# A change to a kernel

A Trainium2 kernel in raw Bass. Each change is traced through the code before it is run; then its result is given, and at the end why.

## The inputs

The reference program's inputs, by name, type and shape:

~~~text
x: float32 [4, 512, 128]
ctx_1024: float32 [4, 32, 128]
L0_attn_ln1_w: float32 [128]
L0_attn_ln2_w: float32 [128]
L0_attn_Wq: float32 [128, 128]
L0_attn_Wk: float32 [128, 128]
L0_attn_Wv: float32 [128, 128]
L0_attn_Wg: float32 [128, 128]
L0_attn_Wo: float32 [128, 128]
L0_attn_gamma: float32 [16]
L0_attn_gn_w: float32 [128]
L0_attn_gn_b: float32 [128]
L0_attn_gate_w: float32 [352, 128]
L0_attn_up_w: float32 [352, 128]
L0_attn_down_w: float32 [128, 352]
L0_xattn_W_q: float32 [128, 128]
L0_xattn_W_k: float32 [128, 128]
L0_xattn_W_v: float32 [128, 128]
L0_xattn_W_o: float32 [128, 128]
L0_ffn_Wr: float32 [128, 8]
L0_ffn_br: float32 [8]
L0_ffn_W1: float32 [8, 128, 512]
L0_ffn_b1: float32 [8, 512]
L0_ffn_W2: float32 [8, 512, 128]
L0_ffn_b2: float32 [8, 128]
L0_ffn_gamma: float32 [128]
L0_ffn_beta: float32 [128]
L0_ffn_token_mask: int32 [4, 256]
~~~

## The kernel

This version passes the check below. Parts that the changes do not touch are left out, as marked.

~~~python
from contextlib import ExitStack
import numpy as np
import concourse.bass as bass
from concourse import mybir
F32 = mybir.dt.float32
BF16 = mybir.dt.bfloat16
I32 = mybir.dt.int32
ALU = mybir.AluOpType
ACT = mybir.ActivationFunctionType
AX = mybir.AxisListType.X
P = 128
NB, T, D = 4, 512, 128
N = NB * T
NT = N // P
TB = T // P
H = 16
DH = D // H
HG = 4
# ... lines 19 to 24 stand in the diff
FB = FF // P
CAP = (N * 5 // 4 + NE - 1) // NE
CH = [128, 128, CAP - 256]
SLOT_A, SLOT_B = 32, CAP // 32
FAR = 4096
BITS = 30
ROUNDS = BITS // 2
PV = 32 + HJ
# ... lines 33 to 40 stand in the diff
    _at += _n
NCONST = _at
W1COLS = {n: (i * 128, 128) for i, n in enumerate(["q", "k", "v", "g", "o"])}
W2COLS = {}
_at = 0
for _name, _n in [("gate", INNER), ("up", INNER), ("down", 3 * 128), ("xq", 128), ("xk", 128), ("xv", 128),
                  ("xo", 128), ("ctx", NB * KC), ("ctxrep", NB * HJ * KC), ("router", NE)]:
    W2COLS[_name] = (_at, _n)
    _at += _n
# ... lines 50 to 60 stand in the diff
        jobs.append((key, sem, value))
    job(("ck",), "ck_ready", 1)
    for b in range(NB):
        job(("cv", b), "cv_ready", b + 1)
# ... lines 65 to 86 stand in the diff
        if b < NB:
            for m in range(3):
                job(("ga", b, m), "silu_ready", 3 * b + m + 1)
# ... lines 90 to 125 left out
def decoder_layer(nc, x, consts, bits, w1, w2, vecs, ew1, ew2, out):
    ctx = ExitStack()
    with ctx:
        def sb(name, shape, dt=F32):
            return ctx.enter_context(nc.sbuf_tensor(name, shape, dt))
        sems = {}
        def sem(name):
            if name not in sems:
                sems[name] = ctx.enter_context(nc.semaphore(name))
            return sems[name]
        ring = [ctx.enter_context(nc.psum_tensor(f"ring{i}", [P, 512], F32)) for i in range(6)]
        ybank = [ctx.enter_context(nc.psum_tensor(f"ybank{i}", [P, 512], F32)) for i in range(2)]
        jobs = plan_psum()
        seq = {key: n for n, (key, _, _) in enumerate(jobs)}
        def bank(key):
            return ring[seq[key] % 6]
        def room(pe, key):
            n = seq[key] - 6
            if n >= 0:
                pe.wait_ge(sem(jobs[n][1]), jobs[n][2])
        bank_full = [sem(f"bank_full{i}") for i in range(6)]
        def filled(eng, key):
            eng.wait_ge(bank_full[seq[key] % 6], seq[key] // 6 + 1)
# ... lines 149 to 151 left out
        Hb = sb("Hb", [P, NT, D])
        HT = sb("HT", [P, N])
        QT = sb("QT", [P, N])
        BIG = sb("BIG", [P, HJ * N])
# ... lines 156 to 168 stand in the diff
        W1 = sb("W1", [P, 5 * 128])
# ... lines 170 to 176 stand in the diff
        stats = sb("stats", [P, NT, 6])
        rstd = sb("rstd", [P, NT])
# ... lines 179 to 184 stand in the diff
        ATT = V
        X3 = GT[:].rearrange("p (t d) -> p t d", d=D)
        OT = M
# ... lines 188 to 194 left out
        def const(name, a=0, n=None):
            at, width = CONST[name]
            return C[:, at + a:at + a + (width if n is None else n)]
        def wa(name, a=0, n=None):
            at, width = W1COLS[name]
            return W1[:, at + a:at + a + (width if n is None else n)]
        def wb(name, a=0, n=None):
            at, width = W2COLS[name]
            return W2[:, at + a:at + a + (width if n is None else n)]
        def vec(name, a=0, n=None):
            at, width = VEC[name]
            return VC[:, at + a:at + a + (width if n is None else n)]
        def tiles(b):
            return slice(TB * b, TB * b + TB)
        def toks(b):
            return slice(T * b, T * b + T)
# ... lines 211 to 217 stand in the diff
        RB = PB[:, 0:2, :].rearrange("p s c -> p (s c)")
        logits = RB[:, 0:128].rearrange("p (t e) -> p t e", e=NE)
        rtmp = RB[:, 128:256].rearrange("p (t e) -> p t e", e=NE)
# ... lines 221 to 233 left out
        posT = PB[:, 3, 0:128]
        posI = PB[:, 3, 128:256].bitcast(I32)
        posA = PB[:, 3, 256:384]
# ... lines 237 to 243 stand in the diff
        key_te = PB[:, 4, 0:128].rearrange("p (t e) -> p t e", e=NE)
        X3F = V
        idx = sb("idx", [P, NE, 3], I32)
        XE = QT[:, 0:9 * (D + NE)].rearrange("p (s c d) -> p s c d", s=3, d=D + NE)
        XET = QT[:, 9 * (D + NE):9 * (D + NE) + 2 * CAP].rearrange("p (s c) -> p s c", s=2)
        H1A = [M[:, 0:FB * CAP].rearrange("p (f c) -> p f c", f=FB),
               QD[:, 0:FB * CAP].rearrange("p (f c) -> p f c", f=FB)]
# ... lines 251 to 256 stand in the diff
            sp.dma_start(C[:], consts).then_inc(sem("in_const"), 16)
            xv = x.rearrange("(t p) d -> p t d", p=P)
            for b in range(NB):
                sp.dma_start(X[:, tiles(b), :], xv[:, tiles(b), :]).then_inc(sem(f"in_x{b}"), 16)
                if b == 0:
                    sp.dma_start(VC[:], vecs).then_inc(sem("in_vec"), 16)
# ... lines 263 to 269 stand in the diff
                sp.wait_ge(sem("x3_ready"), b + 1)
                for dst in (rows[:, 0:D], acc):
                    sp.dma_start(dst.rearrange("(t p) d -> p t d", p=P)[:, tiles(b), :],
                                 X3[:, tiles(b), :]).then_inc(sem("x3_stored"), 16)
            sp.wait_ge(sem("gates_ready"), 1)
            sp.dma_start(rows[:, D:D + NE].rearrange("(t p) e -> p t e", p=P), key_te).then_inc(sem("x3_stored"), 16)
            sp.wait_ge(sem("added"), 16 * 3 * NE)
            for b in range(NB):
                sp.dma_start(AM[:, tiles(b), :], acc.rearrange("(t p) d -> p t d", p=P)[:, tiles(b), :]).then_inc(
                    sem(f"in_sum{b}"), 16)
            for b in range(NB):
                sp.wait_ge(sem("fin_ready"), b + 1)
                sp.dma_start(out.rearrange("(t p) d -> p t d", p=P)[:, tiles(b), :],
                             FIN[:, tiles(b), :]).then_inc(sem("stored"), 16)
# ... lines 284 to 314 stand in the diff
                nc.gpsimd.tensor_tensor(XX[:, tiles(b), :], X[:, tiles(b), :], X1[:, tiles(b), :],
                                        ALU.add).then_inc(sem("xx_ready"), 1)
            pool.wait_ge(sem("x3T_ready"), NB)
# ... lines 318 to 320 left out
            def gather(e):
# ... lines 322 to 324 left out
                for c in range(3):
                    nc.gpsimd.indirect_dma_start(
                        out=XE[0:CH[c], e % 3, c, :], out_offset=None, in_=rows,
                        in_offset=bass.IndirectOffsetOnAxis(ap=idx[0:CH[c], e, c:c + 1], axis=0),
                        bounds_check=N - 1, oob_is_err=False).then_inc(sem(f"gathered{e % 3}"), 16)
# ... lines 330 to 354 left out
        def _(pe):
            def transposes(key, src, n=TB):
                room(pe, key)
                for t in range(n):
                    last = nc.tensor.transpose(bank(key)[:, t * P:(t + 1) * P], src(t), const("ident"))
                last.then_inc(bank_full[seq[key] % 6], 1)
            def done(key, last):
                last.then_inc(bank_full[seq[key] % 6], 1)
# ... lines 363 to 374 left out
            def token_layout(key, b, w):
                room(pe, key)
                for t in range(TB):
                    s = TB * b + t
                    last = nc.tensor.matmul(bank(key)[:, t * D:(t + 1) * D], HT[:, s * P:(s + 1) * P], w,
# ... lines 380 to 386 left out
                token_layout(("kt", b), b, wa("k"))
                token_layout(("v", b), b, wa("v"))
            for b in range(NB):
# ... lines 390 to 448 stand in the diff
                    for t in range(TB):
                        last = nc.tensor.matmul(bank(key)[:, t * D:(t + 1) * D],
                                                YG[:, b % 2, t * P:(t + 1) * P], wa("o"), start=True, stop=True)
# ... lines 452 to 455 left out
            for b in range(NB + 1):
# ... lines 457 to 464 left out
                if b:
# ... lines 466 to 468 left out
                    for t in range(TB):
                        for m in range(3):
                            last = nc.tensor.matmul(bank(key)[:, t * D:(t + 1) * D],
# ... lines 472 to 484 left out
            for s in range(NT + 5):
# ... lines 486 to 494 left out
                if 3 <= s < NT + 3:
# ... lines 496 to 498 left out
                    for g in range(HG):
                        last = nc.tensor.matmul(bank(key)[:, g * PV:(g + 1) * PV],
# ... lines 501 to 507 left out
            for b in range(NB):
# ... lines 509 to 511 left out
                for t in range(TB):
                    s = TB * b + t
                    last = nc.tensor.matmul(bank(key)[:, t * D:(t + 1) * D], OT[:, s * P:(s + 1) * P], wb("xo"),
# ... lines 515 to 543 left out
            for g in range(NE // 2):
# ... lines 545 to 547 left out
                for e in (2 * g, 2 * g + 1):
                    o = bank(key)[0:SLOT_A, (e % 2) * SLOT_B:(e % 2 + 1) * SLOT_B]
                    for t in range(NT):
                        n = e * NT + t
                        nc.tensor.matmul(o, OA[:, n, :], OHI[:, n, :], start=(t == 0), stop=False)
                        last = nc.tensor.matmul(o, OA[:, n, :], OLO[:, n, :], start=False, stop=(t == NT - 1))
# ... lines 554 to 579 left out
        def _(act):
            chain = [0]
            def link(ins):
                chain[0] += 1
                ins.then_inc(sem("act_step"), 1)
                act.wait_ge(sem("act_step"), chain[0])
            def inv_sqrt(dst, tmp, src, name, scale, eps):
                link(nc.scalar.activation(tmp, src, ACT.Ln, bias=const(eps), scale=scale))
                nc.scalar.activation(dst, tmp, ACT.Exp, scale=-0.5).then_inc(sem(name), 1)
            act.preload_act_table_set("natural_log_exp_and_others")
# ... lines 590 to 608 stand in the diff
            for b in range(NB):
                filled(act, ("hT", b))
                nc.scalar.activation(HT[:, toks(b)], bank(("hT", b))[:], ACT.Copy,
# ... lines 612 to 625 stand in the diff
                if b >= 2:
                    act.wait_ge(sem("yg_ready"), b - 1)
                nc.scalar.activation(YN[:, b % 2, :], ybank[b % 2][:], ACT.Identity, bias=gs[:, b, 7:8],
                                     scale=gs[:, b, 6:7]).then_inc(sem("yn_ready"), 1)
# ... lines 630 to 632 left out
            for b in range(NB):
                filled(act, ("h2T", b))
                nc.scalar.activation(HT[:, toks(b)], bank(("h2T", b))[:], ACT.Copy,
                                     scale=vec("ln2")).then_inc(sem("h2T_ready"), 1)
# ... lines 637 to 677 left out
            for e in range(NE):
                for f in range(FB):
# ... lines 680 to 682 left out
                    nc.scalar.activation(H1A[e % 2][:, f, :], bank(("h1", e, f))[:, 0:CAP], ACT.Gelu,
                                         bias=vec("b1", e * FB + f, 1)).then_inc(sem("h1_ready"), 1)
            act.preload_act_table_set("natural_log_exp_and_others")
            def apply(b, dst, which, name):
                act.wait_ge(sem(f"{which}_shift"), b + 1)
                for t in range(TB * b, TB * b + TB):
                    last = nc.scalar.activation(dst[:, t, :], AM[:, t, :], ACT.Identity, bias=lnv[:, t:t + 1],
                                                scale=rstd[:, t:t + 1])
                last.then_inc(sem(name), 1)
# ... lines 692 to 701 left out
        def _(dve):
            chain = [0]
            def link(ins):
                chain[0] += 1
# ... lines 706 to 719 stand in the diff
                    sem(name), 1)
            for b in range(NB):
# ... lines 722 to 725 left out
            for b in range(NB):
                dve.wait_ge(sem("rms_rstd"), b + 1)
# ... lines 728 to 735 stand in the diff
                filled(dve, ("cv", b))
                tt(VX[:, b, :, 0:32].rearrange("p g (j e) -> p g j e", j=HJ),
                   bank(("cv", b))[:, 0:D].rearrange("p (g j e) -> p g j e", g=HG, j=HJ),
                   const("keyhead").unsqueeze(1).unsqueeze(3).to_broadcast([P, HG, HJ, DH]), ALU.mult).then_inc(
                       sem("cv_ready"), 1)
            nc.vector.tensor_copy(VX[:, :, :, 32:PV].rearrange("p b g j -> p (b g) j"),
# ... lines 742 to 806 stand in the diff
            for b in range(NB):
                dve.wait_ge(sem("x1_ready"), b + 1)
# ... lines 809 to 811 left out
            for b in range(NB):
                dve.wait_ge(sem("rms2_rstd"), b + 1)
                tt(Hb[:, tiles(b), :], X1[:, tiles(b), :], rstd[:, tiles(b)].unsqueeze(2).to_broadcast([P, TB, D]),
                   ALU.mult).then_inc(sem("h2_ready"), 1)
            def layer_stats(b, src, which):
                for t in range(TB * b, TB * b + TB):
                    last = nc.vector.bn_stats(stats[:, t, :], src[:, t, :])
                link(last)
                for t in range(TB * b, TB * b + TB):
                    last = nc.vector.bn_aggr(mv[:, t, :], stats[:, t, :])
                last.then_inc(sem(f"{which}_stats"), 1)
            def layer_apply(b, dst, src, which):
                dve.wait_ge(sem(f"{which}_rstd"), b + 1)
                dve.wait_ge(sem(f"{which}_stats"), b + 1)
                for t in range(TB * b, TB * b + TB):
                    last = ts(dst[:, t, :], src[:, t, :], mv[:, t, 0:1], rstd[:, t:t + 1], ALU.subtract, ALU.mult)
                return last
            def mlp_out(b):
                filled(dve, ("dn", b))
                dve.wait_ge(sem("xx_ready"), b + 1)
                tt(R[:, tiles(b), :], by_tile(bank(("dn", b))[:]), XX[:, tiles(b), :], ALU.add).then_inc(
# ... lines 833 to 835 left out
            for b in range(NB):
                for m in range(3):
# ... lines 838 to 842 left out
                    tt(A[0:MB[m], 3 * (b % 2) + m, :], bank(("up", b, m))[0:MB[m], :], SG[0:MB[m], n % 2, :],
                       ALU.mult).then_inc(sem("a_ready"), 1)
# ... lines 845 to 851 stand in the diff
                   CK[:, b * KC:(b + 1) * KC].unsqueeze(1).to_broadcast([P, H, KC]),
                   const("head").unsqueeze(2).to_broadcast([P, H, KC]), ALU.mult).then_inc(sem("kx_ready"), 1)
            for b in range(NB):
                layer_apply(b, X2, R, "ln1").then_inc(sem("x2_ready"), 1)
            def cross_out(s):
# ... lines 857 to 861 left out
                tt(ATT[:, s, :].rearrange("p (g j e) -> p g j e", g=HG, j=HJ),
                   pv[:, :, 0:32].rearrange("p g (j e) -> p g j e", j=HJ),
                   xden[:, s % 2, :].rearrange("p (g j) -> p g j", g=HG).unsqueeze(3).to_broadcast([P, HG, HJ, DH]),
                   ALU.mult).then_inc(sem("att_ready"), 1)
# ... lines 866 to 884 left out
                layer_apply(b, X3, R, "ln2").then_inc(sem("x3_ready"), 1)
            link(nc.vector.tensor_copy(onesb[:], const("same_expert")))
# ... lines 887 to 993 left out
            for b in range(NB + 2):
# ... lines 995 to 1004 left out
                if 1 <= b <= NB:
                    dve.wait_ge(sem("ln3_applied"), b)
                    tt(AM[:, tiles(b - 1), :], AM[:, tiles(b - 1), :],
                       vec("fg").unsqueeze(1).to_broadcast([P, TB, D]), ALU.mult).then_inc(sem("scaled_ready"), 1)
def constants():
    c = np.zeros((P, NCONST), np.float32)
    i, j = np.arange(P)[:, None], np.arange(P)[None, :]
    def put(name, value):
        at, n = CONST[name]
        c[:, at:at + n] = value
# ... lines 1015 to 1026 stand in the diff
    put("iota_a", np.arange(SLOT_A))
    put("iota_b", np.arange(SLOT_B))
    put("token_hi", P * np.arange(NT) - FAR)
# ... lines 1030 to 1039 left out
def kernel(**inputs):
# ... lines 1041 to 1043 left out
    def attn(n):
        return a["L0_attn_" + n]
# ... lines 1046 to 1052 left out
    w2 = np.concatenate([attn("gate_w").T, attn("up_w").T, down.reshape(P, -1)]
                        + [a["L0_xattn_W_" + n].T for n in "qkvo"]
                        + [ctx.reshape(D, -1), ctxrep.reshape(D, -1), a["L0_ffn_Wr"]], 1)
    def row(v):
# ... lines 1057 to 1062 stand in the diff
    ew2 = a["L0_ffn_W2"].reshape(NE, FB, P, D).transpose(2, 0, 1, 3)
    arrays = {"x_dram": a["x"].reshape(N, D), "const_dram": c, "bits_dram": bits, "w1_dram": w1, "w2_dram": w2,
              "vec_dram": vecs, "ew1_dram": ew1, "ew2_dram": ew2}
# ... lines 1066 to 1073 left out
~~~

## The check

Each version is built for the chip and then run in the instruction-level simulator with its race detector on. The run must end, and the outputs must be finite and agree with the reference within bounds. A version can fail by a data race, a semaphore race, a deadlock, NaN or inf, wrong values, a read of memory that it has not written, or a refusal by the build. The simulator fills memory that was never written with NaN and refuses most reads of bytes that still belong to an earlier tile.

## Change 1, to the kernel above

~~~diff
--- before.py
+++ after.py
@@ -19,6 +19,12 @@
 HJ = H // HG
 INNER = 352
 MB = [128, 128, 96]
+CS = 64
+TC = T // CS
+NPAIR = H // 2
+SC = 4
+NS = N // (CS * SC)
+SB = NS // NB
 KC = 32
 NE, TOPK = 8, 2
 FF = 512
@@ -33,8 +39,8 @@
 SCALE = float(DH) ** -0.5
 CONST = {}
 _at = 0
-for _name, _n in [("ident", 128), ("blockdiag", 128), ("headmean", 128), ("causal", 128), ("dist", 128),
-                  ("after", 128), ("same_expert", 128), ("earlier_tile", 128), ("left", 1), ("quad", HJ),
+for _name, _n in [("ident", 128), ("blockdiag", 128), ("headmean", 128), ("causal", CS), ("dist", CS),
+                  ("after", CS), ("same_expert", 128), ("earlier_tile", 128), ("left", 1), ("quad", HJ),
                   ("head", H), ("keyhead", HJ), ("iota_a", SLOT_A), ("iota_b", SLOT_B), ("token_hi", NT), ("token_lo", 1),
                   ("iota_e", NE), ("eps6", 1), ("eps5", 1), ("ones", 128)]:
     CONST[_name] = (_at, _n)
@@ -50,11 +56,18 @@
 NW2 = _at
 VEC = {}
 _at = 0
-for _name, _n in [("ln1", 1), ("ln2", 1), ("gnw", 1), ("gnb", 1), ("gamma_col", 1), ("gamma_row", H),
+for _name, _n in [("ln1", 1), ("ln2", 1), ("gnw", 1), ("gnb", 1), ("gamma_col", 1), ("gamma_row", H), ("gamma_pair", NPAIR),
                   ("br", NE), ("fg", D), ("fb", D), ("b1", NE * FB), ("b2", NE * D)]:
     VEC[_name] = (_at, _n)
     _at += _n
 NVEC = _at
+def states(u, half):
+    chunks = [SC * u + 2 * k + half for k in range(SC // 2)]
+    return [c for c in chunks if c % TC < TC - 1]
+def state_number(c):
+    return (TC - 1) * (c // TC) + c % TC
+def last_state(u, half):
+    return state_number(states(u, half)[-1])
 def plan_psum():
     jobs = []
     def job(key, sem, value):
@@ -65,22 +78,22 @@
     for b in range(NB):
         job(("hT", b), "hT_ready", b + 1)
     for b in range(NB):
-        job(("q", b), "q_ready", b + 1)
-        job(("k", b), "kexp_ready", b + 1)
+        job(("q", b), "qd_ready", b + 1)
+        job(("k", b), "klo_ready", b + 1)
         job(("kt", b), "kd_ready", b + 1)
-        job(("v", b), "v_ready", b + 1)
+        job(("v", b), "vlo_ready", b + 1)
     for b in range(NB):
         job(("g", b), "g_ready", b + 1)
-    for s in range(NT + 4):
-        if s < NT:
+    for u in range(NS + 4):
+        if u < NS:
             for g in range(HG):
-                job(("s", s, g), "p_ready", HG * s + g + 1)
-            if s % TB < TB - 1:
-                job(("kv", s), "state_ready", (TB - 1) * (s // TB) + s % TB + 1)
-        if s >= 5 and s % TB == 1:
-            job(("gn", s // TB - 1), "gn_var", s // TB)
-        if s >= 7 and s % TB == 3:
-            job(("o", s // TB - 1), "x1_ready", s // TB)
+                job(("s", u, g), "p_ready", HG * u + g + 1)
+            for half in range(2):
+                job(("kv", u, half), "raw_ready", last_state(u, half) + 1)
+        if u >= 3 and u % 2 == 1 and u < 3 + 2 * NB:
+            job(("gn", (u - 3) // 2), "gn_var", (u - 1) // 2)
+        if u >= 5 and u % 2 == 1:
+            job(("o", (u - 5) // 2), "x1_ready", (u - 3) // 2)
     for b in range(NB):
         job(("h2T", b), "h2T_ready", b + 1)
     for b in range(NB + 1):
@@ -156,13 +169,16 @@
         QD = sb("QD", [P, N])
         KD = sb("KD", [P, NT, D])
         V = sb("V", [P, NT, D])
-        VZ = sb("VZ", [P, 4, H * D])
+        VZB = sb("VZB", [P, 4 * 2 * N], BF16)[:]
+        VZ = VZB.bitcast(F32).rearrange("p (s c) -> p s c", s=4)
         GT = sb("GT", [P, N])
         M = sb("M", [P, H * P])
         X1 = sb("X1", [P, NT, D])
         PB = sb("PB", [P, 8, 512])
         SQ = sb("SQ", [P, 2, 512])
-        ST = sb("ST", [P, NB * (TB - 1), D])
+        SR = sb("SR", [P, 2, D])
+        SM = sb("SM", [P, 4, D])
+        P32 = sb("P32", [P, 3, 512])
         YN = sb("YN", [P, 2, 512])
         YG = sb("YG", [P, 2, 512])
         C = sb("C", [P, NCONST])
@@ -170,7 +186,7 @@
         W2 = sb("W2", [P, NW2])
         VC = sb("VC", [P, NVEC])
         BT = sb("BT", [P, 3 * ROUNDS], I32)
-        DQ = sb("DQ", [P, P])
+        DQ = sb("DQ", [P, CS])
         DK = sb("DK", [P, P])
         small = sb("small", [P, 256])
         mv = sb("mv", [P, NT, 2])
@@ -179,6 +195,14 @@
         lnv = sb("lnv", [P, NT])
         CK = sb("CK", [P, NB * KC])
         VX = sb("VX", [P, NB, HG, PV])
+        QP = QT[:].bitcast(BF16).rearrange("p (w n) -> p w n", w=2)
+        KE = BIG[:].bitcast(BF16).rearrange(
+            "p (w c j s) -> p w c j s", w=2, j=HJ, s=CS)
+        KP = YG[:].rearrange("p s c -> p (s c)").bitcast(BF16).rearrange("p (s w n) -> p s w n", s=2, w=2)
+        VP = Hb[:].rearrange("p t d -> p (t d)").bitcast(BF16).rearrange("p (w t d) -> p w t d", w=2, d=D)
+        PP = PB[:].rearrange("p s c -> p (s c)").bitcast(BF16).rearrange("p (w s c) -> p w s c", w=2, c=512)
+        VS = VZB.rearrange(
+            "p (u i w r d) -> p u i w r d", u=2, i=SC, w=2, r=NPAIR)
         R = QD[:].rearrange("p (t d) -> p t d", d=D)
         X2 = KD
         XX = VZ[:, 3, :].rearrange("p (t d) -> p t d", d=D)
@@ -211,7 +235,8 @@
         def by_tile(ap):
             return ap.rearrange("p (t d) -> p t d", d=D)
         e_row, lg_row = small[:, 0:H], small[:, 16:16 + H]
-        e_col, lg_col, g128 = small[:, 32:33], small[:, 33:34], small[:, 34:35]
+        e_col, lg_col, g64 = small[:, 32:33], small[:, 33:34], small[:, 34:35]
+        e_pair, lg_pair = small[:, 150:158], small[:, 158:166]
         gs = small[:, 36:68].rearrange("p (b c) -> p b c", b=NB)
         xmax = small[:, 80:112].rearrange("p (s h) -> p s h", s=2)
         xden = small[:, 112:144].rearrange("p (s h) -> p s h", s=2)
@@ -237,7 +262,6 @@
         posB = PB[:, 3, 384:512]
         onesb = sb("onesb", [P, P], BF16)
         cntb = sb("cntb", [P, 4], BF16)
-        VZB = VZ[:].rearrange("p s c -> p (s c)").bitcast(BF16)
         OA = VZB[:, 0:P * SLOT_A].rearrange("p (n a) -> p n a", a=SLOT_A)
         OB, OHI, OLO = [VZB[:, P * (SLOT_A + k * SLOT_B):P * (SLOT_A + (k + 1) * SLOT_B)].rearrange(
             "p (n b) -> p n b", b=SLOT_B) for k in range(3)]
@@ -251,6 +275,11 @@
         YE = PB[:, 5:7, :].rearrange("p s c -> p (s c)")[:, 0:6 * D].rearrange("p (s d) -> p s d", d=D)
         AM = KD
         FIN = HT[:].rearrange("p (t d) -> p t d", d=D)
+        def strips(u, half, part, head):
+            base = VS[CS * head:CS * head + CS, u % 2, half, part, 0, DH * head:DH * head + DH]
+            chunk = SC // 2 * 2 * NPAIR * D
+            return bass.AP(base.tensor, base.offset, [list(base.ap[0]), [chunk, SC // 2], [D + 2 * DH, NPAIR],
+                                                      [1, DH]])
         block = ctx.enter_context(nc.Block())
         @block.sync
         def _(sp):
@@ -263,7 +292,7 @@
                     sp.dma_start(W1[:], w1).then_inc(sem("in_w1"), 16)
             sp.dma_start(W2[:], w2).then_inc(sem("in_w2"), 16)
             sp.dma_start(BT[:], bits).then_inc(sem("in_bits"), 16)
-            sp.wait_ge(sem("av_done"), NT)
+            sp.wait_ge(sem("av_done"), NB * TC)
             sp.dma_start(EW1, ew1).then_inc(sem("in_ew"), 16)
             sp.dma_start(EW2, ew2).then_inc(sem("in_ew"), 16)
             for b in range(NB):
@@ -284,31 +313,38 @@
             sp.wait_ge(sem("stored"), 16 * NB)
         @block.gpsimd
         def _(pool):
-            nc.gpsimd.memset(VZ[:], 0.0).then_inc(sem("vz_zero"), 1)
+            nc.gpsimd.memset(VZ, 0.0).then_inc(sem("vz_zero"), 1)
             pool.wait_ge(sem("vz_zero"), 1)
-            def q_decay(b):
-                pool.wait_ge(sem("q_ready"), b + 1)
-                pool.wait_ge(sem("dq_ready"), 1)
-                nc.gpsimd.tensor_tensor(by_tile(QD[:, toks(b)]), by_tile(QT[:, toks(b)]),
-                                        DQ[:].unsqueeze(1).to_broadcast([P, TB, P]), ALU.mult).then_inc(
-                                            sem("qd_ready"), 1)
-            def spread_v(s):
-                pool.wait_ge(sem("v_ready"), s // TB + 1)
-                if s >= 4:
-                    pool.wait_ge(sem("av_done"), s - 3)
-                if s >= 4:
-                    pool.wait_ge(sem("vz_ready"), s - 3)
-                dst = VZ[:, s % 4, 0:H * D].rearrange("p (h c) -> p h c", h=H)
-                strip = bass.AP(dst.tensor, dst.offset, [list(dst.ap[0]), [D + DH, H], [1, DH]])
-                nc.gpsimd.tensor_copy(strip, V[:, s, :].rearrange("p (h e) -> p h e", h=H)).then_inc(
-                    sem("vz_ready"), 1)
-            for b in range(NB):
-                q_decay(b)
-                if b == 0:
-                    for s in range(4):
-                        spread_v(s)
-            for s in range(4, NT):
-                spread_v(s)
+            def spread_v(u):
+                pool.wait_ge(sem("vlo_ready"), u // SB + 1)
+                if u >= 2:
+                    pool.wait_ge(sem("av_done"), SC * (u - 1))
+                    pool.wait_ge(sem("vz_ready"), 8 * (u - 1))
+                for part in range(2):
+                    for half in range(2):
+                        for head in range(2):
+                            src = VP[CS * half:CS * half + CS, part, 2 * u:2 * u + 2, :].rearrange(
+                                "p t (r a e) -> p t r a e", a=2, e=DH)[:, :, :, head, :]
+                            nc.gpsimd.tensor_copy(strips(u, half, part, head), src).then_inc(sem("vz_ready"), 1)
+                            pool.wait_ge(sem("vz_ready"), 8 * u + 4 * part + 2 * half + head + 1)
+            def mask_state(c):
+                n = state_number(c)
+                pool.wait_ge(sem("raw_ready"), n + 1)
+                if c > 2:
+                    pool.wait_ge(sem("av_done"), c - 2)
+                if n:
+                    pool.wait_ge(sem("state_ready"), n)
+                nc.gpsimd.tensor_tensor(SM[:, c % 4, :], SR[:, n % 2, :], const("blockdiag"), ALU.mult).then_inc(
+                    sem("state_ready"), 1)
+            spread_v(0)
+            for u in range(NS):
+                if u + 1 < NS and u < 1:
+                    spread_v(u + 1)
+                for c in range(SC * u, SC * u + SC):
+                    if c % TC < TC - 1:
+                        mask_state(c)
+                if u >= 1 and u + 1 < NS:
+                    spread_v(u + 1)
             for b in range(NB):
                 pool.wait_ge(sem("x1_ready"), b + 1)
                 pool.wait_ge(sem("h2_ready"), b + 1)
@@ -390,59 +426,70 @@
                 key = ("g", b)
                 room(pe, key)
                 done(key, nc.tensor.matmul(bank(key)[:], wa("g"), HT[:, toks(b)], start=True, stop=True))
-            def scores(s):
-                pe.wait_ge(sem("kexp_ready"), s // TB + 1)
-                pe.wait_ge(sem("q_ready"), s // TB + 1)
+            PARTS = ((0, 0), (0, 1), (1, 0))
+            def scores(u):
+                pe.wait_ge(sem("kexp_ready"), u // SB + 1)
+                pe.wait_ge(sem("qd_ready"), u // SB + 1)
                 for g in range(HG):
-                    key = ("s", s, g)
+                    key = ("s", u, g)
                     room(pe, key)
-                    q = slice(32 * g, 32 * g + 32)
-                    for j in range(HJ):
-                        last = nc.tensor.matmul(bank(key)[:, j * P:(j + 1) * P],
-                                                BIG[q, j * N + s * P:j * N + (s + 1) * P],
-                                                QT[q, s * P:(s + 1) * P], start=True, stop=True)
+                    rows32 = slice(32 * g, 32 * g + 32)
+                    for i in range(SC):
+                        at = slice(CS * (SC * u + i), CS * (SC * u + i + 1))
+                        for r in range(2):
+                            for wk, wq in PARTS:
+                                last = nc.tensor.matmul(bank(key)[:, (2 * i + r) * CS:(2 * i + r + 1) * CS],
+                                                        KE[rows32, wk, SC * u + i, 2 * r:2 * r + 2, :].rearrange(
+                                                            "p j s -> p (j s)"),
+                                                        QP[rows32, wq, at], start=(wk == wq == 0), stop=(wk == 1))
                     done(key, last)
-            def chunk_state(s):
-                key = ("kv", s)
-                pe.wait_ge(sem("kd_ready"), s // TB + 1)
-                pe.wait_ge(sem("v_ready"), s // TB + 1)
-                room(pe, key)
-                done(key, nc.tensor.matmul(bank(key)[:, 0:D], KD[:, s, :], V[:, s, :], start=True, stop=True))
-            def retained(s):
-                b, c = s // TB, s % TB
-                if c == 0 and b >= 2:
+            def chunk_states(u):
+                pe.wait_ge(sem("kd_ready"), u // SB + 1)
+                pe.wait_ge(sem("v_ready"), u // SB + 1)
+                for half in range(2):
+                    key = ("kv", u, half)
+                    room(pe, key)
+                    here = slice(CS * half, CS * half + CS)
+                    for k, c in enumerate(states(u, half)):
+                        last = nc.tensor.matmul(bank(key)[:, k * D:(k + 1) * D], KD[here, c // 2, :],
+                                                V[here, c // 2, :], start=True, stop=True)
+                    done(key, last)
+            def retained(c):
+                b, u, i = c // TC, c // SC, c % SC
+                if c % TC == 0 and b >= 2:
                     pe.wait_ge(sem("yn_ready"), b - 1)
-                y = ybank[b % 2][:, c * P:(c + 1) * P]
-                if c:
-                    pe.wait_ge(sem("state_ready"), (TB - 1) * b + c)
-                    pe.wait_ge(sem("qd_ready"), b + 1)
-                    nc.tensor.matmul(y, ST[:, (TB - 1) * b + c - 1, :], QD[:, s * P:(s + 1) * P],
-                                     start=True, stop=False)
-                pe.wait_ge(sem("vz_ready"), s + 1)
-                for g in range(HG):
-                    pe.wait_ge(sem("p_ready"), HG * s + g + 1)
-                    for j in range(HJ):
-                        h = HJ * g + j
-                        last = nc.tensor.matmul(y, VZ[:, s % 4, h * D:(h + 1) * D],
-                                                PB[:, HG * (s % 2) + g, j * P:(j + 1) * P],
-                                                start=(c == 0 and h == 0), stop=(h == H - 1))
+                y = ybank[b % 2][:, (c % TC) * CS:(c % TC + 1) * CS]
+                if c % TC:
+                    pe.wait_ge(sem("state_ready"), state_number(c - 1) + 1)
+                    nc.tensor.matmul(y, SM[:, (c - 1) % 4, :], QD[:, c * CS:(c + 1) * CS], start=True, stop=False)
+                pe.wait_ge(sem("vz_ready"), 8 * (u + 1))
+                for r in range(NPAIR):
+                    g = r // 2
+                    if i == 0 and r % 2 == 0:
+                        pe.wait_ge(sem("plo_ready"), HG * u + g + 1)
+                    for wv, wp in PARTS:
+                        at = (2 * i + r % 2) * CS
+                        last = nc.tensor.matmul(y, VS[:, u % 2, i, wv, r, :],
+                                                PP[:, wp, HG * (u % 2) + g, at:at + CS],
+                                                start=(c % TC == 0 and r == wv == wp == 0),
+                                                stop=(r == NPAIR - 1 and wv == 1))
                 last.then_inc(sem("av_done"), 1)
-            for s in range(NT + 4):
-                if s < NT:
-                    scores(s)
-                    if s % TB < TB - 1:
-                        chunk_state(s)
-                if 1 <= s <= NT:
-                    retained(s - 1)
-                if s >= 5 and s % TB == 1:
-                    b = s // TB - 1
+            for u in range(NS + 4):
+                if u < NS:
+                    scores(u)
+                    chunk_states(u)
+                if 1 <= u <= NS:
+                    for c in range(SC * (u - 1), SC * u):
+                        retained(c)
+                if u >= 3 and u % 2 == 1 and u < 3 + 2 * NB:
+                    b = (u - 3) // 2
                     key = ("gn", b)
                     room(pe, key)
                     pe.wait_ge(sem("gn_part"), b + 1)
                     done(key, nc.tensor.matmul(bank(key)[:, 0:2], const("headmean"), gs[:, b, 0:2],
                                                start=True, stop=True))
-                if s >= 7 and s % TB == 3:
-                    b = s // TB - 1
+                if u >= 5 and u % 2 == 1:
+                    b = (u - 5) // 2
                     key = ("o", b)
                     room(pe, key)
                     pe.wait_ge(sem("yg_ready"), b + 1)
@@ -590,19 +637,21 @@
             act.wait_ge(sem("in_const"), 16)
             act.wait_ge(sem("in_vec"), 16)
             nc.scalar.activation(e_row, vec("gamma_row"), ACT.Exp, scale=-1.0).then_inc(sem("e_ready"), 1)
+            nc.scalar.activation(e_pair, vec("gamma_pair"), ACT.Exp, scale=-1.0).then_inc(sem("e_ready"), 1)
             nc.scalar.activation(e_col, vec("gamma_col"), ACT.Exp, scale=-1.0).then_inc(sem("e_ready"), 1)
-            act.wait_ge(sem("e1_ready"), 2)
+            act.wait_ge(sem("e1_ready"), 3)
+            link(nc.scalar.activation(lg_pair, e_pair, ACT.Ln))
             link(nc.scalar.activation(lg_row, e_row, ACT.Ln))
             link(nc.scalar.activation(lg_col, e_col, ACT.Ln))
             link(nc.scalar.mul(small[:, 144:145], lg_col, -1.0))
-            nc.scalar.activation(g128, lg_col, ACT.Exp, scale=-float(P)).then_inc(sem("g128_ready"), 1)
+            nc.scalar.activation(g64, lg_col, ACT.Exp, scale=-float(CS)).then_inc(sem("g64_ready"), 1)
             nc.scalar.activation(DQ[:], const("after"), ACT.Exp, scale=small[:, 144:145]).then_inc(sem("dq_ready"), 1)
             link(nc.scalar.mul(small[:, 145:146], const("left"), -1.0))
             nc.scalar.activation(DK[:].rearrange("p (h d) -> p h d", h=H),
                                  lg_row.unsqueeze(2).to_broadcast([P, H, DH]), ACT.Exp,
                                  scale=small[:, 145:146]).then_inc(sem("dk_ready"), 1)
             act.wait_ge(sem("logmask_ready"), 1)
-            nc.scalar.activation(M[:], M[:], ACT.Exp, scale=-1.0).then_inc(sem("mask_exp"), 1)
+            nc.scalar.activation(M[:, 0:512], M[:, 0:512], ACT.Exp, scale=-1.0).then_inc(sem("mask_exp"), 1)
             for b in range(NB):
                 act.wait_ge(sem("rms_sum"), b + 1)
                 inv_sqrt(rstd[:, tiles(b)], lnv[:, tiles(b)], mv[:, tiles(b), 0], "rms_rstd", 1.0 / D, "eps6")
@@ -612,14 +661,30 @@
                                      scale=vec("ln1")).then_inc(sem("hT_ready"), 1)
             for b in range(NB):
                 filled(act, ("q", b))
-                nc.scalar.copy(QT[:, toks(b)], bank(("q", b))[:]).then_inc(sem("q_ready"), 1)
+                nc.scalar.copy(QP[:, 0, toks(b)], bank(("q", b))[:]).then_inc(sem("q_ready"), 1)
+                filled(act, ("k", b))
+                if b >= 2:
+                    act.wait_ge(sem("kexp_ready"), b - 1)
+                nc.scalar.copy(KP[:, b % 2, 0, :], bank(("k", b))[:]).then_inc(sem("k_ready"), 1)
                 filled(act, ("v", b))
+                nc.scalar.copy(VP[:, 0, tiles(b), :], by_tile(bank(("v", b))[:])).then_inc(sem("vhi_ready"), 1)
                 nc.scalar.copy(V[:, tiles(b), :], by_tile(bank(("v", b))[:])).then_inc(sem("v_ready"), 1)
             for b in range(NB):
                 filled(act, ("g", b))
                 nc.scalar.activation(GT[:, toks(b)], bank(("g", b))[:], ACT.Sigmoid).then_inc(sem("g_ready"), 1)
             act.preload_act_table_set("natural_log_exp_and_others")
-            for b in range(NB):
+            for u in range(NS + 4):
+                for g in range(HG) if u < NS else []:
+                    n = HG * u + g
+                    act.wait_ge(sem("p_ready"), n + 1)
+                    if u >= 2:
+                        act.wait_ge(sem("av_done"), SC * (u - 1))
+                    nc.scalar.copy(PP[:, 0, n % 8, :], P32[:, n % 3, :]).then_inc(sem("phi_ready"), 1)
+                if u < 3 or u % 2 == 0:
+                    continue
+                b = (u - 3) // 2
+                if b >= NB:
+                    continue
                 act.wait_ge(sem("gn_var"), b + 1)
                 inv_sqrt(gs[:, b, 5:6], gs[:, b, 4:5], gs[:, b, 3:4], "gn_rstd", -1.0, "eps5")
                 act.wait_ge(sem("gn_affine"), b + 1)
@@ -706,14 +771,17 @@
                 ins.then_inc(sem("dve_step"), 1)
                 dve.wait_ge(sem("dve_step"), chain[0])
             tt, ts, stt = nc.vector.tensor_tensor, nc.vector.tensor_scalar, nc.vector.scalar_tensor_tensor
-            dve.wait_ge(sem("e_ready"), 2)
+            dve.wait_ge(sem("e_ready"), 3)
+            link(ts(e_pair, e_pair, 1e19, None, ALU.min))
+            ts(e_pair, e_pair, 1.0, None, ALU.add).then_inc(sem("e1_ready"), 1)
             link(ts(e_row, e_row, 1e19, None, ALU.min))
             ts(e_row, e_row, 1.0, None, ALU.add).then_inc(sem("e1_ready"), 1)
             link(ts(e_col, e_col, 1e19, None, ALU.min))
             ts(e_col, e_col, 1.0, None, ALU.add).then_inc(sem("e1_ready"), 1)
-            dve.wait_ge(sem("g128_ready"), 1)
-            tt(M[:].rearrange("p (h t) -> p h t", h=H), const("dist").unsqueeze(1).to_broadcast([P, H, P]),
-               lg_row.unsqueeze(2).to_broadcast([P, H, P]), ALU.mult).then_inc(sem("logmask_ready"), 1)
+            dve.wait_ge(sem("g64_ready"), 1)
+            mask = M[:, 0:512].rearrange("p (r t) -> p r t", r=NPAIR)
+            tt(mask, const("dist").unsqueeze(1).to_broadcast([P, NPAIR, CS]),
+               lg_pair.unsqueeze(2).to_broadcast([P, NPAIR, CS]), ALU.mult).then_inc(sem("logmask_ready"), 1)
             def sum_squares(b, src, name):
                 link(tt(by_tile(SQ[:, b % 2, :]), src[:, tiles(b), :], src[:, tiles(b), :], ALU.mult))
                 nc.vector.tensor_reduce(mv[:, tiles(b), 0], by_tile(SQ[:, b % 2, :]), AX, ALU.add).then_inc(
@@ -728,8 +796,8 @@
                 tt(Hb[:, tiles(b), :], X[:, tiles(b), :], rstd[:, tiles(b)].unsqueeze(2).to_broadcast([P, TB, D]),
                    ALU.mult).then_inc(sem("h_ready"), 1)
             dve.wait_ge(sem("mask_exp"), 1)
-            tt(M[:].rearrange("p (h t) -> p h t", h=H), M[:].rearrange("p (h t) -> p h t", h=H),
-               const("causal").unsqueeze(1).to_broadcast([P, H, P]), ALU.mult).then_inc(sem("mask_ready"), 1)
+            tt(mask, mask, const("causal").unsqueeze(1).to_broadcast([P, NPAIR, CS]), ALU.mult).then_inc(
+                sem("mask_ready"), 1)
             filled(dve, ("ck",))
             nc.vector.tensor_copy(CK[:], bank(("ck",))[:, 0:NB * KC]).then_inc(sem("ck_ready"), 1)
             for b in range(NB):
@@ -742,65 +810,96 @@
                                   const("keyhead").unsqueeze(1).to_broadcast([P, NB * HG, HJ])).then_inc(
                                       sem("vx_ready"), 1)
             for b in range(NB):
-                filled(dve, ("k", b))
-                tt(BIG[:].rearrange("p (j n) -> p j n", j=HJ)[:, :, toks(b)],
-                   bank(("k", b))[:].unsqueeze(1).to_broadcast([P, HJ, T]),
-                   const("quad").unsqueeze(2).to_broadcast([P, HJ, T]), ALU.mult).then_inc(sem("kexp_ready"), 1)
+                filled(dve, ("q", b))
+                dve.wait_ge(sem("q_ready"), b + 1)
+                tt(QP[:, 1, toks(b)], bank(("q", b))[:], QP[:, 0, toks(b)], ALU.subtract).then_inc(sem("qlo_ready"), 1)
+                dve.wait_ge(sem("dq_ready"), 1)
+                tt(QD[:, toks(b)].rearrange("p (c t) -> p c t", t=CS),
+                   bank(("q", b))[:].rearrange("p (c t) -> p c t", t=CS),
+                   DQ[:].unsqueeze(1).to_broadcast([P, TC, CS]), ALU.mult).then_inc(sem("qd_ready"), 1)
+                dve.wait_ge(sem("k_ready"), b + 1)
+                if b >= 2:
+                    dve.wait_ge(sem("kexp_ready"), b - 1)
+                tt(KP[:, b % 2, 1, :], bank(("k", b))[:], KP[:, b % 2, 0, :], ALU.subtract).then_inc(
+                    sem("klo_ready"), 1)
                 filled(dve, ("kt", b))
                 dve.wait_ge(sem("dk_ready"), 1)
                 tt(KD[:, tiles(b), :], by_tile(bank(("kt", b))[:]), DK[:].unsqueeze(1).to_broadcast([P, TB, D]),
                    ALU.mult).then_inc(sem("kd_ready"), 1)
+                dve.wait_ge(sem("klo_ready"), b + 1)
+                for w in range(2):
+                    for j in range(HJ):
+                        last = ts(KE[:, w, TC * b:TC * b + TC, j, :],
+                                  KP[:, b % 2, w, :].rearrange("p (c s) -> p c s", s=CS), const("quad", j, 1), None, ALU.mult)
+                last.then_inc(sem("kexp_ready"), 1)
+                filled(dve, ("v", b))
+                dve.wait_ge(sem("v_ready"), b + 1)
+                tt(VP[:, 1, tiles(b), :], by_tile(bank(("v", b))[:]), VP[:, 0, tiles(b), :], ALU.subtract).then_inc(
+                    sem("vlo_ready"), 1)
             dve.wait_ge(sem("mask_ready"), 1)
-            for s in range(NT + 4):
-                gb = s // TB - 1
-                if s >= 5 and s % TB == 1:
-                    b = gb
-                    dve.wait_ge(sem("av_done"), TB * (b + 1))
+            def score_rest(n):
+                dve.wait_ge(sem("phi_ready"), n + 1)
+                tt(PP[:, 1, n % 8, :], P32[:, n % 3, :], PP[:, 0, n % 8, :], ALU.subtract).then_inc(
+                    sem("plo_ready"), 1)
+            for u in range(NS + 4):
+                if u >= 3 and u % 2 == 1 and u < 3 + 2 * NB:
+                    b = (u - 3) // 2
+                    dve.wait_ge(sem("av_done"), TC * (b + 1))
                     link(nc.vector.bn_stats(stats[:, b, :], ybank[b % 2][:]))
                     link(nc.vector.bn_aggr(gs[:, b, 0:2], stats[:, b, :]))
                     stt(gs[:, b, 1:2], gs[:, b, 0:1], gs[:, b, 0:1], gs[:, b, 1:2], ALU.mult, ALU.add).then_inc(
                         sem("gn_part"), 1)
-                if s >= 6 and s % TB == 2:
-                    b = gb
+                if u >= 4 and u % 2 == 0:
+                    b = (u - 4) // 2
                     dve.wait_ge(sem("gn_rstd"), b + 1)
                     link(tt(gs[:, b, 6:7], gs[:, b, 5:6], vec("gnw"), ALU.mult))
                     link(stt(gs[:, b, 7:8], gs[:, b, 2:3], gs[:, b, 6:7], vec("gnb"), ALU.mult, ALU.subtract))
                     ts(gs[:, b, 7:8], gs[:, b, 7:8], -1.0, None, ALU.mult).then_inc(sem("gn_affine"), 1)
-                if s < NT:
+                if u < NS:
                     for g in range(HG):
-                        filled(dve, ("s", s, g))
-                        if s >= 2 and g == 0:
-                            dve.wait_ge(sem("av_done"), s - 1)
-                            dve.wait_ge(sem("p_ready"), HG * (s - 1))
-                        tt(PB[:, HG * (s % 2) + g, :], bank(("s", s, g))[:], M[:, g * 512:(g + 1) * 512],
-                           ALU.mult).then_inc(sem("p_ready"), 1)
-                    c = s % TB
-                    if c < TB - 1:
-                        n = (TB - 1) * (s // TB) + c
-                        filled(dve, ("kv", s))
-                        if c == 0:
-                            tt(ST[:, n, :], bank(("kv", s))[:, 0:D], const("blockdiag"), ALU.mult).then_inc(
-                                sem("state_ready"), 1)
+                        n = HG * u + g
+                        filled(dve, ("s", u, g))
+                        if n >= 3:
+                            dve.wait_ge(sem("plo_ready"), n - 2)
+                        tt(P32[:, n % 3, :].rearrange("p (i c) -> p i c", i=SC),
+                           bank(("s", u, g))[:].rearrange("p (i c) -> p i c", i=SC),
+                           M[:, g * P:(g + 1) * P].unsqueeze(1).to_broadcast([P, SC, P]), ALU.mult).then_inc(
+                               sem("p_ready"), 1)
+                        if n:
+                            score_rest(n - 1)
+                    for c in range(SC * u, SC * u + SC):
+                        if c % TC == TC - 1:
+                            continue
+                        n = state_number(c)
+                        half = c % 2
+                        filled(dve, ("kv", u, half))
+                        if n >= 2:
+                            dve.wait_ge(sem("state_ready"), n - 1)
+                        k = states(u, half).index(c)
+                        kv = bank(("kv", u, half))[:, k * D:(k + 1) * D]
+                        if c % TC == 0:
+                            nc.vector.tensor_copy(SR[:, n % 2, :], kv).then_inc(sem("raw_ready"), 1)
                         else:
-                            dve.wait_ge(sem("state_ready"), n)
-                            link(tt(SQ[:, 0, 0:D], bank(("kv", s))[:, 0:D], const("blockdiag"), ALU.mult))
-                            stt(ST[:, n, :], ST[:, n - 1, :], g128, SQ[:, 0, 0:D], ALU.mult, ALU.add).then_inc(
-                                sem("state_ready"), 1)
-                if s >= 5 and s % TB == 1:
-                    b = gb
+                            dve.wait_ge(sem("raw_ready"), n)
+                            stt(SR[:, n % 2, :], SR[:, (n - 1) % 2, :], g64, kv, ALU.mult, ALU.add).then_inc(
+                                sem("raw_ready"), 1)
+                if u == NS:
+                    score_rest(HG * NS - 1)
+                if u >= 3 and u % 2 == 1 and u < 3 + 2 * NB:
+                    b = (u - 3) // 2
                     filled(dve, ("gn", b))
                     link(nc.vector.tensor_copy(gs[:, b, 2:4], bank(("gn", b))[:, 0:2]))
                     stt(gs[:, b, 3:4], gs[:, b, 2:3], gs[:, b, 2:3], gs[:, b, 3:4], ALU.mult,
                         ALU.subtract).then_inc(sem("gn_var"), 1)
-                if s >= 6 and s % TB == 2:
-                    b = gb
+                if u >= 4 and u % 2 == 0:
+                    b = (u - 4) // 2
                     dve.wait_ge(sem("yn_ready"), b + 1)
                     dve.wait_ge(sem("g_ready"), b + 1)
                     if b >= 2:
                         filled(dve, ("o", b - 2))
                     tt(YG[:, b % 2, :], YN[:, b % 2, :], GT[:, toks(b)], ALU.mult).then_inc(sem("yg_ready"), 1)
-                if s >= 7 and s % TB == 3:
-                    b = gb
+                if u >= 5 and u % 2 == 1:
+                    b = (u - 5) // 2
                     filled(dve, ("o", b))
                     tt(X1[:, tiles(b), :], by_tile(bank(("o", b))[:]), X[:, tiles(b), :], ALU.add).then_inc(
                         sem("x1_ready"), 1)
@@ -845,7 +944,7 @@
                 if b:
                     mlp_out(b - 1)
             mlp_out(NB - 1)
-            dve.wait_ge(sem("av_done"), NT)
+            dve.wait_ge(sem("av_done"), NB * TC)
             dve.wait_ge(sem("ck_ready"), 1)
             for b in range(NB):
                 tt(KX[:, b, :].rearrange("p (h k) -> p h k", h=H),
@@ -1015,12 +1114,13 @@
     put("ident", i == j)
     put("blockdiag", i // DH == j // DH)
     put("headmean", (i // DH == j // DH) / DH)
-    put("causal", j >= i)
-    put("dist", np.maximum(j - i, 0))
-    put("after", j + 1)
+    jc = np.arange(CS)[None, :]
+    put("causal", jc >= i % CS)
+    put("dist", np.maximum(jc - i % CS, 0))
+    put("after", jc + 1)
     put("same_expert", i // NT == j // NT)
     put("earlier_tile", (i // NT == j // NT) & (i % NT < j % NT))
-    put("left", P - 1 - i)
+    put("left", CS - 1 - i % CS)
     put("quad", (i % 32) // DH == np.arange(HJ))
     put("head", i // DH == np.arange(H))
     put("keyhead", i // KC == np.arange(HJ))
@@ -1057,6 +1157,7 @@
         return np.broadcast_to(v.reshape(1, -1), (P, v.size))
     vecs = np.concatenate([attn("ln1_w")[:, None], attn("ln2_w")[:, None], attn("gn_w")[:, None],
                            attn("gn_b")[:, None], np.repeat(attn("gamma"), DH)[:, None], row(attn("gamma")),
+                           attn("gamma").reshape(NPAIR, 2).T.repeat(CS, 0),
                            row(a["L0_ffn_br"]), row(a["L0_ffn_gamma"]), row(a["L0_ffn_beta"]),
                            a["L0_ffn_b1"].reshape(NE * FB, P).T, row(a["L0_ffn_b2"])], 1)
     ew1 = a["L0_ffn_W1"].transpose(1, 0, 2)
~~~

### Trace

1. Hunks in order.
 - Constants: CS=64, TC=8, NPAIR=8, SC=4, NS=8, SB=2; causal, dist and after shrink to 64 columns; `gamma_pair` is added; helpers `states` and `state_number`.
 - `plan_psum`: q, k and v get new release semaphores; the s, kv, gn and o order is now by u in 0..11.
 - Buffers: VZ becomes a view of bf16 `VZB`; ST goes; SR, SM and P32 are new; DQ shrinks; views QP, KE, KP, VP, PP, VS.
 - `small`: g64, e_pair, lg_pair. `strips` is new. SP waits `av_done` 32.
 - Pool: `spread_v(u)`, `mask_state(c)`. PE: `scores`, `chunk_states`, `retained`.
 - ACT: e_pair, hi copies, `phi_ready`. DVE: 64-wide mask, qlo/klo/vlo, KE, P32, PP low half, SR.
 - Host: constants and `vecs`.

2. Space. New: SR 1024, SM 2048, P32 6144, VC +32. Gone: ST 6144, C 768, DQ 256. Net +2080 bytes. The full sum per partition follows.
 - Nine 8 KiB buffers (X, Hb, HT, QT, QD, KD, V, GT, X1), taking X as 8192: 73728. M 8192, BIG 32768, VZB 32768, PB 16384, SQ 4096, SR+SM+P32 9216, YN+YG 8192. Subtotal 185344.
 - C is 1054 columns, 4216. W1 2560, W2 2248 columns 8992, VC 1349 columns 5396, BT 180, DQ 256, DK 512, small 1024, mv 128, stats 384, rstd and lnv 128, CK 512, VX 2304, onesb 256, cntb 8, idx 96. Subtotal 26952.
 - Total 212296, against about 208 KiB (212992), the usable size the Trainium skill gives on its SBUF page. About 696 bytes remain, less some padding. Lines 149-151, 188-194 and 221-233 are left out and could hold another buffer; the printed total fits narrowly.

3. View sizes. QP 2·2048 bf16 = QT. KE 2·32·4·64 = 16384 bf16 = BIG. KP 2048 = YG. VP 4096 = Hb. PP 8192 = PB. VS 2·4·2·8·128 = 16384 = VZB. All match. `e_pair` 150:158 and `lg_pair` 158:166 clear 144 and 145.

4. Are the strips right? The i step is 2·8·128=2048, so `chunk` = 2·2·8·128 = 4096 is two chunks, matching chunk 2k+half. The r step D+2·DH moves one slot and 16 channels; start 8·head gives channel 8(2r+head). The source tile 2u+k, partitions 64·half, goes to partitions 64·head, at legal quadrant starts. Strips land in the same places each turn, so the memset zeros survive. The tensor handle is bf16, so offsets count bf16 elements. Three free dims are used. Pool waits after each copy.

5. Arithmetic. KE gives 128 stationary columns (j,s) for pair r; the result column is (2i+r)·64. P32 is viewed i by 128 with M[:, 128g:128g+128], pairs 2g and 2g+1; `gamma_pair` repeats each row 64 times, so partition 64a+s holds head 2r+a. `dist`, `left` and `after` are within 64, and g64 = exp(-64·lg): the recurrence is consistent. PARTS drops only lo·lo. Each score group starts at (0,0) and stops at (1,0).

6. Does a start flag harm another group? In ring banks the groups run one after another. In ybank, the state matmul at chunk c clears bits of columns already finished; its own later matmuls accumulate. Chunk 0 starts at r=0. `chunk_states` uses row tiles 0 and 64, which the skill's PSUM page forbids together in one bank; each half has its own bank, and reuse goes through `room`.

7. q, k, v banks. ACT copies q; DVE waits `q_ready` before reading, and release is `qd_ready`, the later DVE read. k: ACT, `k_ready`, then klo. v: two ACT copies, `v_ready`, then vlo. Two engines never read a bank together. The KP slot at b=2: ACT waits `kexp_ready` 1, which b=0's last KE write raises. DVE does likewise, and waits `klo_ready` before reading its own low half.

8. Does VP overwrite Hb early? ACT writes VP after `filled(("v", b))`; PE reaches that after every hT transpose, in PE's order. Hb's rewrite for h2 follows DVE's last x1, hence `av_done` 32 and every `spread_v`. YG over KP comes after all KE work on DVE.

9. P32 and PP. For n=3, DVE waits `plo_ready` 1, and that low part waited `phi_ready` 1, so ACT's read is over. PP slot n%8 at u=2: ACT waits `av_done` 4, all of group 0; DVE's low write follows phi. PE waits `plo_ready` 4u+g+1, which covers hi too. The last `score_rest(31)` runs at u=8.

10. States. c=7, 15, 23, 31 are skipped. u=1: half 0 is [4,6], release 7; half 1 is [5], release 6; DVE raises raw in c order 4,5,6. SR slot n waits `state_ready` n-1, Pool's read of n-2. The recurrence waits `raw_ready` n. At c=8 (n=7), is SR[1] still being read by n=6? Group 2's scores wait `plo_ready` 9, raised after it on DVE; closed. The SM slot of c was last read by retained(c-3) at the latest; `av_done` c-2 covers it.

11. Cycle between Pool, PE and DVE? Mask(4u+3) needs `av_done` 4u+1, thus retained(4u), in PE trip u+1. That needs plo through 4u+3, which DVE issues in trip u+1 at g=0, before its states; `spread_v(u)`, for u >= 2 after the masks of u-1; and state 4u-1 or a fresh batch. DVE at c=4u+5 needs mask(4u+3): available by then. `spread_v(u)` needs only group u-2 done. No cycle.

12. Norm jobs. u=3: DVE waits `av_done` 8; PE trip 2 does chunks 4..7 with plo 8 from n=8 in DVE trip 2. gn 0 follows group 2's retained, whose plo 12 comes from n=12 of DVE trip 3, before DVE waits for gn. ACT trip 3 does phi 12..15, then `gn_var`, and waits for `gn_affine` from the start of DVE trip 4, before DVE needs phi 16. yg 0 at u=4, o 0 at u=5. Retained(16) waits `yn_ready` 1, given in ACT trip 3. Last: gn 3 at u=9, yg at 10, o 3 at 11 within range 12; ACT skips b=4.

13. Ring across the extra job: s(4,3) needs kv(3,0), kv(4,1) needs gn 0; both are released in DVE trip 3 before DVE needs them. The plan order s, kv, gn, o matches PE's order.

14. Operands. stt in SR takes one PSUM input; Pool touches only SBUF; bf16 outputs go to SBUF. Writes into PSUM come from PE only. All new semaphores are incremented by one engine each. Later waits on `av_done` that are printed were changed to 32; other uses of p_ready or ST in left-out lines cannot be seen.

15. Weighing: no fault was found. The riskiest access is SM's four-slot reuse between Pool and PE, closed by `pool.wait_ge(sem("av_done"), c - 2)`. The remaining doubt is the narrow space margin and the unseen lines. The forecast is a pass.

Verdict before the run: it passes the check (chance of passing: 77 in 100).

### Result

The version passed the check.

## Why change 1 passed

A near version failed with a data race:

~~~text
RaceCondition: Single-core race (core 0)
WRITE(SR) without proper synchronization with prior op READ(SR) which is Pool instruction #29, but this WRITE is only synchronized with Pool instructions through #28.
Prior Instruction I-153 :  PL TensorTensor wait:S[state_ready]>=6 out=[dt.float32@SM_set+256:[[512, 128], [1, 128]]] in=[dt.float32@SR_set:[[256, 128], [1, 128]], dt.float32@C_set+128:[[1054, 128], [1, 128]]] op=AluOpType.mult  update:S[state_ready]++1
Current Instruction I-4381 : DVE TensorCopy wait:S[state_ready]>=6 out=[dt.float32@SR_set:[[256, 128], [1, 128]]] in=[dt.float32@ring3_set:[[512, 128], [1, 128]]]  update:S[raw_ready]++1
~~~

From that version to this one:

~~~diff
--- before.py
+++ after.py
@@ -335,5 +335,5 @@
                 if n:
                     pool.wait_ge(sem("state_ready"), n)
-                nc.gpsimd.tensor_tensor(SM[:, c % 4, :], SR[:, c % 2, :], const("blockdiag"), ALU.mult).then_inc(
+                nc.gpsimd.tensor_tensor(SM[:, c % 4, :], SR[:, n % 2, :], const("blockdiag"), ALU.mult).then_inc(
                     sem("state_ready"), 1)
             spread_v(0)
@@ -879,8 +879,8 @@
                         kv = bank(("kv", u, half))[:, k * D:(k + 1) * D]
                         if c % TC == 0:
-                            nc.vector.tensor_copy(SR[:, c % 2, :], kv).then_inc(sem("raw_ready"), 1)
+                            nc.vector.tensor_copy(SR[:, n % 2, :], kv).then_inc(sem("raw_ready"), 1)
                         else:
                             dve.wait_ge(sem("raw_ready"), n)
-                            stt(SR[:, c % 2, :], SR[:, (c - 1) % 2, :], g64, kv, ALU.mult, ALU.add).then_inc(
+                            stt(SR[:, n % 2, :], SR[:, (n - 1) % 2, :], g64, kv, ALU.mult, ALU.add).then_inc(
                                 sem("raw_ready"), 1)
                 if u == NS:
~~~

The riskiest spot is the two-slot `SR`, shared by DVE and Pool. DVE guards each write from state 2 on with `dve.wait_ge(sem("state_ready"), n - 1)`. Pool raises `state_ready` once per masked state, so that wait covers Pool's reads up to state n-2. A two-slot ring is safe with it only when the slot is also counted by state: `SR[:, n % 2, :]`.

Chunk number and state number part at the end of each batch, because `if c % TC == TC - 1:` skips chunk 7. Chunk 6 is state 6, and chunk 8 is state 7.

With `c % 2`, chunks 6 and 8 both take slot 0. Chunk 8 then waits only for `state_ready` 6, which says nothing about Pool's read of state 6. The message shows this. I-153 writes `SM_set+256`, slot 2, hence c = 6, and waits `state_ready` >= 6, hence n = 6. I-4381 is the TensorCopy into the same `SR_set`, also waiting for 6.

With `n % 2`, state 7 takes slot 1. Pool last read that slot for state 5, whose increment is the sixth. The rule comes from the code's counts, and the message confirms it.

On a chip. No chip run of this version is shown, and a pass in the simulator leaves that open.

The trace in hindsight. Step 10 decided it: "SR slot n waits `state_ready` n-1, Pool's read of n-2", and it tested c=8, n=7, the write that raced in the near version. Its question about n=6 concerns DVE's own recurrence read of SR[1], which precedes the copy on the same engine. Step 15 named `SM` as the riskiest access; the near version broke in `SR` instead.

Recounted and holding: 212296 bytes (the message's row stride of 1054 matches C), the ring pairs of step 13 and the norm trips of step 12.

The pass settles the space doubt and the left-out uses noted in steps 2 and 14, as far as the checker goes.

To carry over. When a buffer ring is guarded by a semaphore that counts only some loop trips, check that the slot index uses that same count, and test the first trip after a skipped one.
